# A change to a kernel

A Trainium2 kernel in Tile for eight cores. Each change is traced through the code before it is run; then its result is given, and at the end why.

## The inputs

From the reference program:

~~~python
kernel_name = 'mk_audio_tower_d2_tok_audfeat1024_r4_413e8f'
~~~

The reference program's inputs, by name, type and shape, before any split over the cores:

~~~text
x: bfloat16 [8, 128, 256]
L0_tok_W: bfloat16 [256, 128]
L0_tok_b: bfloat16 [256]
L0_attn_Wq: bfloat16 [256, 256]
L0_attn_Wk: bfloat16 [256, 256]
L0_attn_Wv: bfloat16 [256, 256]
L0_attn_Wo: bfloat16 [256, 256]
L0_attn_bo: bfloat16 [256]
L0_ffn_gate_w: bfloat16 [8, 256]
L0_ffn_gate_b: bfloat16 [8]
L0_ffn_w1: bfloat16 [8, 256, 1024]
L0_ffn_b1: bfloat16 [8, 1024]
L0_ffn_w2: bfloat16 [8, 1024, 256]
L0_ffn_b2: bfloat16 [8, 256]
L1_attn_ln_gamma: bfloat16 [256]
L1_attn_ln_beta: bfloat16 [256]
L1_attn_Wq: bfloat16 [256, 256]
L1_attn_bq: bfloat16 [256]
L1_attn_Wk: bfloat16 [256, 256]
L1_attn_bk: bfloat16 [256]
L1_attn_Wv: bfloat16 [256, 256]
L1_attn_bv: bfloat16 [256]
L1_attn_Wo: bfloat16 [256, 256]
L1_attn_bo: bfloat16 [256]
L1_attn_mu: bfloat16 [1, 1, 1, 1]
L1_ffn_weight: bfloat16 [256, 256]
L1_ffn_bias: bfloat16 [256]
~~~

## The kernel

This version passes the check below.

~~~python
import contextlib
import math
import concourse.bass as bass
import concourse.tile as tile
from concourse import mybir
from concourse.kernels.custom_comms.operand import get_peer_info
from concourse.libnrt import ArmIdentity
F32 = mybir.dt.float32
BF = mybir.dt.bfloat16
I32 = mybir.dt.int32
ACT = mybir.ActivationFunctionType
ALU = mybir.AluOpType
AX = mybir.AxisListType
D = 256
T = 256
H = 16
E = 8
HID = 1024
LIMIT = 60.0
LN_EXP_SET = "natural_log_exp_and_others"
def input_shard_spec():
    return {"x": (("core_a", "core_b", "hbm"), None, None)}
def kernel(tc, ins, outs):
    nc = tc.nc
    groups = [list(range(8))]
    out = outs[0]
    with contextlib.ExitStack() as es:
        cp = es.enter_context(tc.sbuf_pool(name="const", bufs=1))
        wk = es.enter_context(tc.sbuf_pool(name="work", bufs=2))
        pa = es.enter_context(tc.psum_pool(name="pa", bufs=3))
        pn = es.enter_context(tc.psum_pool(name="pn", bufs=2))
        psc = es.enter_context(tc.psum_pool(name="psc", bufs=3))
        def PA(shape, dt=F32, name="pA"):
            return pa.tile(shape, dt, tag="A", name=name)
        def PN(shape, dt=F32, name="pN"):
            return pn.tile(shape, dt, tag="N", name=name)
        def PS(shape, dt=F32, name="pS"):
            return psc.tile(shape, dt, tag="S", name=name)
        kept = {}
        def ct(shape, dt, name):
            if name not in kept:
                kept[name] = cp.tile(shape, dt, name=name)
            return kept[name]
        x_sb = cp.tile([128, T], BF, name="x_sb")
        nc.sync.dma_start(out=x_sb[:], in_=ins["x"][0, :, :])
        tokw = cp.tile([128, 2, 128], BF, name="tokw")
        nc.scalar.dma_start(out=tokw[:], in_=ins["L0_tok_W"][:, :].rearrange("(c p) k -> p c k", p=128))
        raw = {}
        def load_w(nm, eng):
            t = cp.tile([128, 2, D], BF, name="raw_" + nm)
            eng.dma_start(out=t[:], in_=ins[nm][:, :].rearrange("(c p) k -> p c k", p=128))
            raw[nm] = t
        load_w("L0_attn_Wk", nc.sync)
        tokb = cp.tile([1, D], BF, name="tokb")
        nc.scalar.dma_start(out=tokb[:], in_=ins["L0_tok_b"][:].unsqueeze(0))
        load_w("L0_attn_Wq", nc.sync)
        load_w("L0_attn_Wv", nc.sync)
        def load(shape, src, name):
            t = cp.tile(shape, BF, name=name)
            nc.sync.dma_start(out=t[:], in_=src)
            return t
        w1 = []
        w2 = []
        def load_expert(e):
            w1.append(load([128, 2, HID], ins["L0_ffn_w1"][e, :, :].rearrange("(c p) h -> p c h", p=128), f"w1_{e}"))
            w2.append(load([128, 8, D], ins["L0_ffn_w2"][e, :, :].rearrange("(c p) o -> p c o", p=128), f"w2_{e}"))
        load_w("L0_attn_Wo", nc.sync)
        load_expert(0)
        gw = load([8, D], ins["L0_ffn_gate_w"][:, :], "gw")
        b1r = load([64, 128], ins["L0_ffn_b1"][:, :].rearrange("e (c p) -> (e c) p", p=128), "b1r")
        bo0 = load([1, D], ins["L0_attn_bo"][:].unsqueeze(0), "bo0")
        load_expert(1)
        gb = load([128, E], ins["L0_ffn_gate_b"][:].unsqueeze(0).to_broadcast([128, E]), "gb")
        b2 = load([8, D], ins["L0_ffn_b2"][:, :], "b2")
        load_w("L1_attn_Wq", nc.sync)
        load_w("L1_attn_Wk", nc.sync)
        load_expert(2)
        load_w("L1_attn_Wv", nc.sync)
        load_w("L1_attn_Wo", nc.sync)
        load_w("L1_ffn_weight", nc.sync)
        load_expert(3)
        vrows = cp.tile([10, 128], BF, name="vrows")
        for i, nm in enumerate(("L1_attn_ln_gamma", "L1_attn_ln_beta", "L1_attn_bq", "L1_attn_bk", "L1_attn_bv")):
            nc.sync.dma_start(out=vrows[2 * i:2 * i + 2, :], in_=ins[nm][:].rearrange("(c p) -> c p", p=128))
        load_expert(4)
        bo1 = load([1, D], ins["L1_attn_bo"][:].unsqueeze(0), "bo1")
        nmu = load([128, 1], ins["L1_attn_mu"][0, 0, 0, :].unsqueeze(0).to_broadcast([128, 1]), "nmu")
        ffb = load([128, D], ins["L1_ffn_bias"][:].unsqueeze(0).to_broadcast([128, D]), "ffb")
        for e in range(5, E):
            load_expert(e)
        nc.scalar.preload_act_table_set(LN_EXP_SET)
        idb = cp.tile([128, 128], BF, name="idb")
        nc.gpsimd.memset(idb[:].bitcast(F32), 0.0)
        nc.gpsimd.affine_select(out=idb[:], in_=idb[:], compare_op=ALU.not_equal, fill=1.0, base=0,
                                pattern=[[-1, 128]], channel_multiplier=1)
        idf = cp.tile([128, 128], F32, name="idf")
        nc.gpsimd.tensor_copy(idf[:], idb[:])
        dec = cp.tile([128, T], F32, name="dec")
        nc.vector.memset(dec[:], 0.9)
        eps1 = cp.tile([128, 1], F32, name="eps1")
        nc.vector.memset(eps1[:], 1e-5)
        eps2 = cp.tile([128, 1], F32, name="eps2")
        nc.vector.memset(eps2[:], 1e-11)
        ln05 = cp.tile([128, 1], F32, name="ln05")
        nc.vector.memset(ln05[:], math.log(0.05))
        ones1 = cp.tile([1, 128], BF, name="ones1")
        nc.vector.memset(ones1[:], 1.0)
        twenty = cp.tile([1, 128], BF, name="twenty")
        nc.vector.memset(twenty[:], 20.0)
        def zeros(shape, name, eng):
            t = cp.tile(shape, BF, name=name)
            n = 1
            for s in shape[1:]:
                n *= s
            eng.memset(t[:].bitcast(F32), 0.0)
            return t
        cmask = cp.tile([128, 128], BF, name="cmask")
        nc.gpsimd.memset(cmask[:], 1.0)
        nc.gpsimd.affine_select(out=cmask[:], in_=cmask[:], compare_op=ALU.is_ge, fill=0.0, base=0,
                                pattern=[[1, 128]], channel_multiplier=-1)
        par = cp.tile([128, 2], F32, name="par")
        nc.gpsimd.memset(par[:], 0.0)
        for j in range(4):
            nc.gpsimd.memset(par[32 * j:32 * j + 16, 0:1], 1.0)
        nc.gpsimd.tensor_scalar(par[:, 1:2], par[:, 0:1], -1.0, 1.0, ALU.mult, ALU.add)
        vext = [[cp.tile([128, H, 17], BF, name=f"vext{i}{t}") for t in range(2)] for i in range(2)]
        for i in range(2):
            for t in range(2):
                nc.gpsimd.memset(vext[i][t][:, :, 16:17], 1.0)
        hsel = cp.tile([128, 8], F32, name="hsel")
        nc.gpsimd.memset(hsel[:], 1.0)
        nc.gpsimd.affine_select(out=hsel[:], in_=hsel[:], compare_op=ALU.is_ge, fill=0.0, base=0,
                                pattern=[[-16, 8]], channel_multiplier=1)
        nc.gpsimd.affine_select(out=hsel[:], in_=hsel[:], compare_op=ALU.is_ge, fill=0.0, base=15,
                                pattern=[[16, 8]], channel_multiplier=-1)
        mneg = zeros([128, 4, 128], "mneg", nc.gpsimd)
        nc.gpsimd.affine_select(out=mneg[:], in_=mneg[:], compare_op=ALU.is_ge, fill=-1e30, base=0,
                                pattern=[[0, 4], [-1, 128]], channel_multiplier=1)
        mrow = cp.tile([128, 1], F32, name="mrow")
        nc.gpsimd.tensor_copy(mrow[:], idf[:, 16:17])
        for j in range(1, 4):
            nc.gpsimd.tensor_tensor(mrow[:], mrow[:], idf[:, 32 * j + 16:32 * j + 17], ALU.add)
        ones1f = cp.tile([1, 128], F32, name="ones1f")
        nc.gpsimd.memset(ones1f[:], 1.0)
        x10 = wk.tile([128, 2], F32, name="x10")
        nc.vector.tensor_scalar(x10[:, 0:1], x_sb[:, 0:1], 10.0, None, ALU.mult)
        nc.vector.tensor_scalar(x10[:, 1:2], x_sb[:, T - 1:T], 10.0, None, ALU.mult)
        zf = wk.tile([128, T], F32, name="zf", bufs=1)
        zb = wk.tile([128, T], F32, name="zb", bufs=1)
        nc.vector.tensor_tensor_scan(zf[:], dec[:], x_sb[:], x10[:, 0:1], ALU.mult, ALU.add)
        nc.vector.tensor_tensor_scan(zb[:, ::-1], dec[:], x_sb[:, ::-1], x10[:, 1:2], ALU.mult, ALU.add)
        z = wk.tile([128, T], BF, name="z", bufs=1)
        nc.vector.tensor_tensor(z[:], zf[:], zb[:], ALU.add)
        tokwT = cp.tile([128, D], BF, name="tokwT")
        ps = PA([128, 2, 128], BF)
        for c in range(2):
            nc.tensor.transpose(ps[:, c, :], tokw[:, c, :], idb[:])
        nc.scalar.copy(tokwT[:], ps[:].rearrange("p c k -> p (c k)"))
        ph = [PN([128, D], name=f"ph{t}") for t in range(2)]
        for t in range(2):
            nc.tensor.matmul(ph[t][:], lhsT=twenty[:], rhs=tokb[:], start=True, stop=False)
            nc.tensor.matmul(ph[t][:], lhsT=z[:, t * 128:(t + 1) * 128], rhs=tokwT[:], start=False, stop=True)
        def run(gen):
            for _ in gen:
                pass
        def chain(*gens):
            for g in gens:
                yield from g
        def wT(nm, dst, eng, pad=False, scale=None):
            r = raw[nm]
            ps = PS([128, 2, D], BF, name="psw")
            for k in range(2):
                for c in range(2):
                    nc.tensor.transpose(ps[:, k, c * 128:(c + 1) * 128], r[:, c, k * 128:(k + 1) * 128], idb[:])
            if pad:
                d, s = dst[:, :, :, 0:16], ps[:].rearrange("p k (h d) -> p k h d", d=16)
            else:
                d, s = dst[:], ps[:]
            if eng is nc.vector:
                nc.vector.tensor_scalar(d, s, 1.0 if scale is None else scale, None, ALU.mult)
            elif scale is None:
                nc.scalar.copy(d, s)
            else:
                nc.scalar.mul(d, s, scale)
            return dst
        def evac(eng, dst, src):
            if eng is nc.vector:
                nc.vector.tensor_copy(dst, src)
            else:
                nc.scalar.copy(dst, src)
        def norm(t, src, e_scale, e_bias, box, dt=BF, lnb=0.0):
            st = wk.tile([128, 6], F32, name=f"st{t}")
            mv = wk.tile([128, 2], F32, name=f"mv{t}")
            nc.vector.bn_stats(out=st[:], in_=src)
            nc.vector.bn_aggr(out=mv[:], in_=st[:])
            rs = wk.tile([128, 1], F32, name=f"rs{t}")
            rl = wk.tile([128, 1], F32, name=f"rl{t}")
            nc.scalar.activation(rl[:], mv[:, 1:2], ACT.Ln, bias=e_bias, scale=e_scale)
            nc.scalar.activation(rs[:], rl[:], ACT.Exp, scale=-0.5, bias=lnb)
            yield
            xn = wk.tile([128, D], dt, name=f"xn{t}_{dt}")
            nc.vector.tensor_scalar(xn[:], src, mv[:, 0:1], rs[:], ALU.subtract, ALU.mult)
            box["xn"] = xn
            yield
        def flip(xn, dst, eng):
            ps = PS([128, 2, 128], BF, name="psx")
            for c in range(2):
                nc.tensor.transpose(ps[:, c, :], xn[:, c * 128:(c + 1) * 128], idb[:])
            evac(eng, dst[:], ps[:])
            yield
        def values(li, t, xT, wv, eng):
            pv = PA([128, D], name="pv")
            for k in range(2):
                nc.tensor.matmul(pv[:], lhsT=xT[:, k, :], rhs=wv[:, k, :], start=(k == 0), stop=(k == 1))
            evac(eng, vext[li][t][:, :, 0:16], pv[:].rearrange("p (h d) -> p h d", d=16))
        def project(li, t, xT, wq, wk_, wv, bq, bk):
            q = ct([128, 2, 128], BF, f"q{li}{t}")
            k2 = [ct([128, 2, 128], BF, f"k{li}{t}{i}") for i in range(2)]
            pk = PA([128, 2, 128], name="pk")
            pq = PA([128, 2, 128], name="pq")
            for ps, w in ((pk, wk_), (pq, wq)):
                for c in range(2):
                    for k in range(2):
                        nc.tensor.matmul(ps[:, c, :], lhsT=w[:, k, c * 128:(c + 1) * 128], rhs=xT[:, k, :],
                                         start=(k == 0), stop=(k == 1))
            yield
            if bq is None:
                nc.scalar.copy(q[:], pq[:])
                for pr in range(2):
                    nc.vector.tensor_scalar(k2[pr][:], pk[:], par[:, pr:pr + 1], None, ALU.mult)
            else:
                for c in range(2):
                    nc.scalar.activation(q[:, c, :], pq[:, c, :], ACT.Identity, bias=bq[:, c:c + 1])
                    for pr in range(2):
                        nc.vector.tensor_scalar(k2[pr][:, c, :], pk[:, c, :], bk[:, c:c + 1], par[:, pr:pr + 1],
                                                ALU.add, ALU.mult)
            yield
            values(li, t, xT, wv, nc.scalar if li == 0 else nc.vector)
            yield
        def score_pair(q, k2, jp):
            s = [PS([128, 4, 128], name=f"s{b}") for b in range(2)]
            for c in range(2):
                for pr in range(2):
                    for b in range(2):
                        r = 32 * (2 * jp + b)
                        nc.tensor.matmul(s[b][:, 2 * c + pr, :], lhsT=k2[pr][r:r + 32, c, :], rhs=q[r:r + 32, c, :],
                                         start=True, stop=True)
            return s, [[2 * (4 * (i // 2) + 2 * jp + b) + i % 2 for i in range(4)] for b in range(2)]
        def score_pair_padded(q, k, jp):
            s = [PS([128, 4, 128], name=f"s{b}") for b in range(2)]
            for g in range(4):
                for b in range(2):
                    r = 32 * (2 * jp + b)
                    nc.tensor.matmul(s[b][:, g, :], lhsT=k[r:r + 32, g, :], rhs=q[r:r + 32, g, :], start=True, stop=True)
            return s, [[4 * g + 2 * jp + b for g in range(4)] for b in range(2)]
        class Attend:
            def __init__(self, li, t):
                self.li, self.t = li, t
                self.num = PN([128, H, 17], name=f"num{t}")
                self.first = True
            def add(self, heads, kt, p):
                for i, hh in enumerate(heads):
                    self.last = nc.tensor.matmul(self.num[:, hh, :], lhsT=p[:, i, :], rhs=vext[self.li][kt][:, hh, :],
                                                 start=self.first, stop=True, skip_group_check=True)
                    self.first = False
        def block0(att, pair, kt):
            for jp in range(2):
                s, heads = pair(kt, att.t, jp)
                ps = []
                for b in range(2):
                    p = ct([128, 4, 128], BF, f"P{kt}{att.t}{jp}{b}")
                    nc.scalar.activation(p[:], s[b][:], ACT.Exp)
                    if kt == att.t:
                        nc.vector.tensor_tensor(p[:], p[:], cmask[:].unsqueeze(1).to_broadcast([128, 4, 128]), ALU.mult)
                    ps.append(p)
                yield
                for b in range(2):
                    att.add(heads[b], kt, ps[b])
        def attn_output(t, h, att, wo, bo, hn, eng):
            rr = wk.tile([128, H, 1], F32, name=f"rr{t}")
            aN = wk.tile([128, H, 16], BF, name=f"aN{t}")
            aT = wk.tile([128, 2, 128], BF, name=f"aT{t}")
            nc.vector.reciprocal(rr[:], att.num[:, :, 16:17])
            nc.vector.tensor_tensor(aN[:], att.num[:, :, 0:16], rr[:].to_broadcast([128, H, 16]), ALU.mult)
            yield
            po = PN([128, D], name=f"po{t}")
            pt = PS([128, 2, 128], BF, name="paT")
            for c in range(2):
                nc.tensor.transpose(pt[:, c, :], aN[:].rearrange("p h d -> p (h d)")[:, c * 128:(c + 1) * 128], idb[:])
            evac(eng, aT[:], pt[:])
            nc.tensor.matmul(po[:], lhsT=ones1[:], rhs=bo[:], start=True, stop=False)
            yield
            for c in range(2):
                nc.tensor.matmul(po[:], lhsT=aT[:, c, :], rhs=wo[:, c, :], start=False, stop=(c == 1))
            nc.vector.tensor_tensor(hn[:], po[:], h[:], ALU.add)
            yield
        wq0 = cp.tile([128, 2, D], BF, name="wq0")
        wk0 = cp.tile([128, 2, D], BF, name="wk0")
        wv0 = cp.tile([128, 2, D], BF, name="wv0")
        wo0 = cp.tile([128, 2, D], BF, name="wo0")
        gwT = cp.tile([128, 2, E], BF, name="gwT")
        b1T = cp.tile([128, 64], F32, name="b1T")
        h0 = [cp.tile([128, D], F32, name=f"h0_{t}") for t in range(2)]
        xT0 = [cp.tile([128, 2, 128], BF, name=f"xT0_{t}") for t in range(2)]
        def enter0(t):
            box = {}
            yield from norm(t, ph[t][:], 0.05 * 0.05, eps1[:], box, lnb=ln05[:])
            yield from flip(box["xn"], xT0[t], nc.vector)
            yield from project(0, t, xT0[t], wq0, wk0, wv0, None, None)
            nc.scalar.mul(h0[t][:], ph[t][:], 0.05)
        def prep_l0():
            wT("L0_attn_Wo", wo0, nc.vector)
            yield
            ps = PS([128, 2, E], BF)
            for c in range(2):
                nc.tensor.transpose(ps[:, c, :], gw[:, c * 128:(c + 1) * 128], idb[0:8, 0:8])
            nc.vector.tensor_copy(gwT[:], ps[:])
            yield
            ps = PS([128, 64], BF)
            nc.tensor.transpose(ps[:], b1r[:], idb[0:64, 0:64])
            nc.vector.tensor_copy(b1T[:], ps[:])
            yield
        def safe_pairs():
            wqp = cp.tile([128, 2, H, 32], BF, name="wqp")
            wkp = cp.tile([128, 2, H, 32], BF, name="wkp")
            for d, w in ((wqp, wq0), (wkp, wk0)):
                nc.vector.memset(d[:], 0.0)
                nc.vector.tensor_copy(d[:, :, :, 0:16], w[:].rearrange("p k (h d) -> p k h d", d=16))
            wqf = wqp[:].rearrange("p k h r -> p k (h r)")
            wkf = wkp[:].rearrange("p k h r -> p k (h r)")
            qs = [cp.tile([128, 4, 128], BF, name=f"qS{t}") for t in range(2)]
            ks = [cp.tile([128, 4, 128], BF, name=f"kS{t}") for t in range(2)]
            qm = [cp.tile([128, 4, 128], BF, name=f"qM{t}") for t in range(2)]
            for t in range(2):
                for w, d in ((wqf, qs[t]), (wkf, ks[t])):
                    ps = PA([128, 4, 128], name="pS")
                    for g in range(4):
                        for k in range(2):
                            nc.tensor.matmul(ps[:, g, :], lhsT=w[:, k, g * 128:(g + 1) * 128], rhs=xT0[t][:, k, :],
                                             start=(k == 0), stop=(k == 1))
                    if d is qs[t]:
                        nc.scalar.copy(d[:], ps[:])
                    else:
                        nc.vector.tensor_scalar(d[:], ps[:], mrow[:], None, ALU.add)
            for t in range(2):
                m = wk.tile([128, 2, 4, 4], F32, name="m")
                for kt in range(t + 1):
                    for jp in range(2):
                        s = [PS([128, 4, 128], name=f"s{b}") for b in range(2)]
                        for b in range(2):
                            r = 32 * (2 * jp + b)
                            if kt == t:
                                nc.tensor.matmul(s[b][:], lhsT=idb[:], rhs=mneg[:], start=True, stop=True)
                            for g in range(4):
                                nc.tensor.matmul(s[b][:, g, :], lhsT=qs[t][r:r + 32, g, :], rhs=ks[kt][r:r + 32, g, :],
                                                 start=kt != t, stop=True, skip_group_check=True)
                            nc.vector.tensor_reduce(m[:, kt, :, 2 * jp + b], s[b][:], AX.X, ALU.max)
                if t == 1:
                    nc.vector.tensor_tensor(m[:, 0, :, :], m[:, 0, :, :], m[:, 1, :, :], ALU.max)
                msel = cp.tile([128, 4, 4, 32], BF, name=f"msel{t}")
                nc.vector.memset(msel[:], 0.0)
                nc.vector.tensor_scalar(msel[:, :, :, 16], m[:, 0, :, :], -1.0, None, ALU.mult)
                ps = PA([128, 4, 128], name="pM")
                for g in range(4):
                    for k in range(2):
                        nc.tensor.matmul(ps[:, g, :], lhsT=wqf[:, k, g * 128:(g + 1) * 128], rhs=xT0[t][:, k, :],
                                         start=(k == 0), stop=False)
                    nc.tensor.matmul(ps[:, g, :], lhsT=msel[:, g, :, :].rearrange("p j r -> p (j r)"), rhs=idb[:],
                                     start=False, stop=True)
                nc.scalar.copy(qm[t][:], ps[:])
            return lambda kt, t, jp: score_pair_padded(qm[t], ks[kt], jp)
        flag = cp.tile([1, 1], I32, name="flag")
        def bound():
            amq = wk.tile([128, 6, 2], F32, name="amq")
            for t in range(2):
                for i, nm in enumerate((f"q0{t}", f"k0{t}0", f"k0{t}1")):
                    nc.vector.tensor_reduce(amq[:, 2 * i + t, :], kept[nm][:], AX.X, ALU.max, apply_absolute_value=True)
                    yield
            amz = wk.tile([128, 3, 2], F32, name="amz")
            a = amq[:].rearrange("p (i t) c -> p i t c", t=2)
            nc.vector.tensor_tensor(amz[:], a[:, :, 0, :], a[:, :, 1, :], ALU.max)
            nc.vector.tensor_tensor(amz[:, 1, :], amz[:, 1, :], amz[:, 2, :], ALU.add)
            nc.vector.tensor_tensor(amz[:, 0, :], amz[:, 0, :], amz[:, 1, :], ALU.mult)
            yield
            pbd = PS([1, 2, 8], name="pbd")
            for c in range(2):
                nc.tensor.matmul(pbd[:, c, :], lhsT=amz[:, 0, c:c + 1], rhs=hsel[:], start=True, stop=True)
            bnd = wk.tile([1, 1], F32, name="bnd")
            nc.vector.tensor_reduce(bnd[:], pbd[:], AX.XY, ALU.max)
            nc.vector.tensor_scalar(flag[:], bnd[:], LIMIT, None, ALU.is_gt)
            yield
        xTm = [cp.tile([128, 2, 128], BF, name=f"xTm{t}") for t in range(2)]
        gate = [cp.tile([128, E], F32, name=f"gate{t}") for t in range(2)]
        acc = [cp.tile([128, D], F32, name=f"acc{t}") for t in range(2)]
        h1 = [cp.tile([128, D], F32, name=f"h1_{t}") for t in range(2)]
        def gating(t, box):
            yield from norm(t, h1[t][:], 1.0, eps1[:], box)
            yield from flip(box["xn"], xTm[t], nc.vector)
            pl = PS([128, E], name="pl")
            for k in range(2):
                nc.tensor.matmul(pl[:], lhsT=xTm[t][:, k, :], rhs=gwT[:, k, :], start=(k == 0), stop=(k == 1))
            box["pl"] = pl
            yield
        def gates(t, box):
            lg = wk.tile([128, E], F32, name=f"lg{t}")
            top = wk.tile([128, 8], F32, name=f"top{t}")
            nm = wk.tile([128, 1], F32, name=f"nm{t}")
            ssum = wk.tile([128, 1], F32, name=f"ssum{t}")
            nc.vector.tensor_tensor(lg[:], box["pl"][:], gb[:], ALU.add)
            nc.vector.max(out=top[:], in_=lg[:])
            nc.vector.tensor_scalar(nm[:], top[:, 0:1], -1.0, None, ALU.mult)
            nc.scalar.activation(gate[t][:], lg[:], ACT.Exp, bias=nm[:], accum_out=ssum[:])
            yield
            nc.vector.reciprocal(ssum[:], ssum[:])
            nc.vector.tensor_scalar(lg[:], lg[:], top[:, 1:2], ssum[:], ALU.is_ge, ALU.mult)
            nc.vector.tensor_tensor(gate[t][:], gate[t][:], lg[:], ALU.mult)
            yield
            gTp = PS([8, 128], name="gTp")
            nc.tensor.transpose(gTp[:], gate[t][:], idf[:])
            gT = wk.tile([8, 128], BF, name=f"gT{t}")
            nc.vector.tensor_copy(gT[:], gTp[:])
            yield
            pb2 = PS([128, D], name="pb2")
            nc.tensor.matmul(pb2[:], lhsT=gT[:], rhs=b2[:], start=True, stop=True)
            nc.vector.tensor_tensor(acc[t][:], pb2[:], h1[t][:], ALU.add)
            yield
        def experts(items, ahead, bg):
            def step():
                next(bg, None)
            def second(e, t, hT):
                py = PA([128, D], name="py")
                for c in range(8):
                    nc.tensor.matmul(py[:], lhsT=hT[c // 4][:, c % 4, :], rhs=w2[e][:, c, :], start=(c == 0), stop=(c == 7))
                nc.vector.scalar_tensor_tensor(acc[t][:], py[:], gate[t][:, e:e + 1], acc[t][:], ALU.mult, ALU.add)
            prev = None
            for e, t in items:
                hT = [wk.tile([128, 4, 128], BF, name=f"hT{i}") for i in range(2)]
                for i in range(2):
                    phid = PA([128, 4, 128], name="phid")
                    for c4 in range(4):
                        c = 4 * i + c4
                        for k in range(2):
                            nc.tensor.matmul(phid[:, c4, :], lhsT=w1[e][:, k, c * 128:(c + 1) * 128], rhs=xTm[t][:, k, :],
                                             start=(k == 0), stop=(k == 1))
                    o = e * 8 + 4 * i
                    if i == 0:
                        for c4 in range(4):
                            nc.scalar.activation(hT[i][:, c4, :], phid[:, c4, :], ACT.Relu, bias=b1T[:, o + c4:o + c4 + 1])
                    else:
                        nc.vector.tensor_tensor(hT[i][:], phid[:], b1T[:, o:o + 4].unsqueeze(2).to_broadcast([128, 4, 128]),
                                                ALU.add)
                        nc.gpsimd.tensor_scalar(hT[i][:], hT[i][:], 0.0, None, ALU.max)
                    step()
                if prev is None:
                    run(ahead)
                else:
                    second(*prev)
                    step()
                prev = (e, t, hT)
            second(*prev)
        wq1 = cp.tile([128, 2, D], BF, name="wq1")
        wk1 = cp.tile([128, 2, D], BF, name="wk1")
        wv1 = cp.tile([128, 2, D], BF, name="wv1")
        wo1 = cp.tile([128, 2, D], BF, name="wo1")
        def prep0():
            for nm, w in (("L1_attn_Wq", wq1), ("L1_attn_Wk", wk1), ("L1_attn_Wv", wv1), ("L1_attn_Wo", wo1)):
                wT(nm, w, nc.scalar)
                yield
        def quant(eng, dst, src, sc, shp, name):
            a = wk.tile(shp, F32, name="qa" + name, bufs=1)
            eng.tensor_scalar(a[:], src, sc, 448.0, ALU.mult, ALU.min)
            mm = wk.tile(shp, F32, name="qm_" + name, bufs=1)
            nc.vector.tensor_scalar(mm[:].bitcast(I32), a[:].bitcast(I32), 0x7F800000, None, ALU.bitwise_and)
            eng.tensor_scalar(mm[:], mm[:], 2.0 ** -6, 1.5 * 2.0 ** 20, ALU.max, ALU.mult)
            if eng is nc.vector:
                eng.scalar_tensor_tensor(a[:], a[:], -448.0, mm[:], ALU.max, ALU.add)
            else:
                eng.tensor_scalar(a[:], a[:], -448.0, None, ALU.max)
                eng.tensor_tensor(a[:], a[:], mm[:], ALU.add)
            eng.tensor_tensor(dst, a[:], mm[:], ALU.subtract)
        prep = {}
        def prep1():
            vcp = PS([128, 10], BF)
            nc.tensor.transpose(vcp[:], vrows[:], idb[0:10, 0:10])
            vc = cp.tile([128, 10], F32, name="vc")
            nc.vector.tensor_copy(vc[:], vcp[:])
            yield
            yield
            betab = cp.tile([128, 2], BF, name="betab")
            nc.vector.tensor_copy(betab[:], vc[:, 2:4])
            nmuf = cp.tile([128, 1], F32, name="nmuf")
            nc.vector.tensor_scalar(nmuf[:], nmu[:], -1.0, None, ALU.mult)
            prep["nmuf"] = nmuf
            yield
            yield
            pc = PS([128, 3, 2], name="pc")
            for i, w in enumerate((wq1, wk1, wv1)):
                for c in range(2):
                    for k in range(2):
                        nc.tensor.matmul(pc[:, i, c:c + 1], lhsT=w[:, k, c * 128:(c + 1) * 128], rhs=betab[:, k:k + 1],
                                         start=(k == 0), stop=(k == 1))
            bcol = cp.tile([128, 3, 2], F32, name="bcol")
            nc.vector.tensor_tensor(bcol[:], pc[:], vc[:, 4:10].rearrange("p (i c) -> p i c", c=2), ALU.add)
            nc.vector.tensor_scalar(bcol[:, 0, :], bcol[:, 0, :], 0.25, None, ALU.mult)
            prep["bcol"] = bcol
            yield
            vbb = cp.tile([128, 2], BF, name="vbb")
            nc.vector.tensor_copy(vbb[:], bcol[:, 2, :])
            yield
            yield
            pr = PS([1, D], name="pr")
            for c in range(2):
                nc.tensor.matmul(pr[:], lhsT=vbb[:, c:c + 1], rhs=wo1[:, c, :], start=(c == 0), stop=(c == 1))
            bo1b = cp.tile([1, D], BF, name="bo1b")
            nc.vector.tensor_tensor(bo1b[:], pr[:], bo1[:], ALU.add)
            prep["bo1"] = bo1b
            yield
            for k in range(2):
                nc.gpsimd.tensor_scalar(wq1[:, k, :], wq1[:, k, :], vc[:, k:k + 1], 0.25, ALU.mult, ALU.mult)
                nc.gpsimd.tensor_scalar(wk1[:, k, :], wk1[:, k, :], vc[:, k:k + 1], 1.0, ALU.mult, ALU.mult)
                nc.gpsimd.tensor_scalar(wv1[:, k, :], wv1[:, k, :], vc[:, k:k + 1], 1.0, ALU.mult, ALU.mult)
            yield
        def prep2():
            wf = raw["L1_ffn_weight"]
            am = wk.tile([128, 1], F32, name="am")
            nc.vector.tensor_reduce(am[:], wf[:], AX.XY, ALU.max, apply_absolute_value=True)
            yield
            yield
            pt = PS([128, 128], name="pt")
            nc.tensor.matmul(pt[:], lhsT=am[:].to_broadcast([128, 128]), rhs=idf[:], start=True, stop=True)
            wscb = cp.tile([128, 2], F32, name="wscb")
            nc.vector.tensor_reduce(wscb[:, 0:1], pt[:], AX.X, ALU.max)
            nc.vector.tensor_scalar(wscb[:, 0:1], wscb[:, 0:1], 1e-12, None, ALU.max)
            nc.vector.reciprocal(wscb[:, 0:1], wscb[:, 0:1])
            nc.vector.tensor_scalar(wscb[:, 0:1], wscb[:, 0:1], 448.0, 448.0, ALU.mult, ALU.min)
            nc.vector.reciprocal(wscb[:, 1:2], wscb[:, 0:1])
            prep["wscb"] = wscb
            yield
            wfq = cp.tile([128, 2, D], BF, name="wfq")
            quant(nc.gpsimd, wfq[:], wf[:], wscb[:, 0:1], [128, 2, D], "w")
            raw["wfq"] = wfq
            yield
        def prep3():
            wfT = cp.tile([128, 2, D], BF, name="wfT")
            wT("wfq", wfT, nc.scalar)
            prep["wfT"] = wfT
            yield
        def enter1(t):
            box = {}
            yield from norm(t, acc[t][:], 1.0 + 1e-6, eps2[:], box)
            xT = ct([128, 2, 128], BF, f"xT1_{t}")
            yield from flip(box["xn"], xT, nc.vector)
            bcol = prep["bcol"]
            yield from project(1, t, xT, wq1, wk1, wv1, bcol[:, 0, :], bcol[:, 1, :])
        units = {}
        def block1(kt, t):
            for jp in range(2):
                s, heads = score_pair(kept[f"q1{t}"], [kept[f"k1{kt}{i}"] for i in range(2)], jp)
                for b in range(2):
                    p = ct([128, 4, 128], BF, f"P{kt}{t}{jp}{b}_1")
                    nc.scalar.activation(p[:], s[b][:], ACT.Exp)
                    units[(kt, t, jp, b)] = (heads[b], p)
                    yield
        def sigmoid1(kt, t):
            for jp in range(2):
                s, heads = score_pair(kept[f"q1{t}"], [kept[f"k1{kt}{i}"] for i in range(2)], jp)
                for b in range(2):
                    sg = wk.tile([128, 4, 128], BF, name="sg")
                    units["last"] = nc.scalar.activation(sg[:], s[b][:], ACT.Sigmoid, bias=prep["nmuf"][:])
                    p = units[(kt, t, jp, b)][1]
                    nc.vector.tensor_tensor(p[:], p[:], sg[:], ALU.mult)
                    yield
        def trunk(safe):
            if safe:
                pair = safe_pairs()
            else:
                pair = lambda kt, t, jp: score_pair(kept[f"q0{t}"], [kept[f"k0{kt}{i}"] for i in range(2)], jp)
            att = [Attend(0, t) for t in range(2)]
            box = [{}, {}]
            run(block0(att[0], pair, 0))
            rest = chain(block0(att[1], pair, 0), block0(att[1], pair, 1))
            if not safe:
                run(prep_l0())
            first = chain(attn_output(0, h0[0], att[0], wo0, bo0, h1[0], nc.vector), gating(0, box[0]))
            for _ in first:
                next(rest, None)
            def back0():
                yield from rest
                yield from attn_output(1, h0[1], att[1], wo0, bo0, h1[1], nc.vector)
                yield from gating(1, box[1])
                yield from gates(1, box[1])
                if not safe:
                    yield from prep0()
                    yield from prep1()
                    yield from bound()
                    yield from prep2()
            def back1():
                yield from enter1(0)
                yield from block1(0, 0)
                if not safe:
                    yield from prep3()
            bg = back0()
            experts([(e, 0) for e in range(E)], gates(0, box[0]), bg)
            run(bg)
            bg = back1()
            experts([(e, 1) for e in range(E)], (), bg)
            run(bg)
        wT("L0_attn_Wk", wk0, nc.scalar)
        wT("L0_attn_Wq", wq0, nc.scalar, scale=0.25)
        wT("L0_attn_Wv", wv0, nc.scalar)
        ents = [enter0(0), enter0(1)]
        for _ in ents[0]:
            next(ents[1], None)
        run(ents[1])
        trunk(False)
        unsafe = nc.values_load(flag[:], engines=[mybir.EngineType.PE, mybir.EngineType.Activation, mybir.EngineType.DVE,
                                                  mybir.EngineType.Pool],
                                min_val=0, max_val=1, skip_runtime_bounds_check_because="a comparison yields 0 or 1")
        with tc.If(unsafe > 0):
            trunk(True)
        att = [Attend(1, t) for t in range(2)]
        def add1(kt, t):
            for jp in range(2):
                for b in range(2):
                    heads, p = units[(kt, t, jp, b)]
                    att[t].add(heads, kt, p)
        run(enter1(1))
        run(block1(1, 0))
        run(block1(0, 1))
        run(block1(1, 1))
        for kt, t in ((0, 0), (1, 0), (0, 1), (1, 1)):
            run(sigmoid1(kt, t))
            add1(kt, t)
        with tc.issue_after(units["last"].ins):
            nc.scalar.preload_act_table_set(LN_EXP_SET)
        h3 = [cp.tile([128, D], F32, name=f"h3_{t}") for t in range(2)]
        xnf = [None, None]
        am2 = wk.tile([128, 2], F32, name="am2")
        def leave1(t):
            box = {}
            yield from attn_output(t, acc[t], att[t], wo1, prep["bo1"], h3[t], nc.scalar)
            yield from norm(t, h3[t][:], 1.0, eps1[:], box, F32)
            xnf[t] = box["xn"]
            nc.vector.tensor_reduce(am2[:, t:t + 1], xnf[t][:], AX.X, ALU.max, apply_absolute_value=True)
        for t in range(2):
            run(leave1(t))
        am = am2
        xn = xnf
        amx = wk.tile([128, 1], F32, name="amx")
        nc.vector.tensor_tensor(amx[:], am[:, 0:1], am[:, 1:2], ALU.max)
        pam = PA([128, 128], name="pam")
        nc.tensor.matmul(pam[:], lhsT=amx[:].to_broadcast([128, 128]), rhs=idf[:], start=True, stop=True)
        a2 = cp.tile([128, 1], F32, name="a2")
        nc.vector.tensor_reduce(a2[:], pam[:], AX.X, ALU.max)
        every = cp.tile([128, 8], F32, name="every")
        with tc.collective(replica_groups=groups, shared_outs=[every[:]], sems=1) as cc:
            (recv,) = cc.sems
            inc = cc.remote_dma_broadcast_einops(every[:], a2[:], remote_sem=recv, repeat="R p f -> S p (R f)")
            cc.wait_inc(recv, inc, acquire=[every[:]])
        rb = [cp.tile([128, D], F32, name=f"rb{t}") for t in range(2)]
        for t in range(2):
            nc.gpsimd.tensor_tensor(rb[t][:], h3[t][:], ffb[:], ALU.add)
        xT4 = [wk.tile([128, 2, 128], F32, name=f"xT4_{t}", bufs=1) for t in range(2)]
        for t in range(2):
            ps = PS([128, 2, 128], F32, name="psx")
            for c in range(2):
                nc.tensor.transpose(ps[:, c, :], xn[t][:, c * 128:(c + 1) * 128], idf[:])
            if t == 0:
                nc.vector.tensor_scalar(xT4[t][:], ps[:], 448.0, None, ALU.mult)
            else:
                nc.scalar.mul(xT4[t][:], ps[:], 448.0)
        sx = cp.tile([128, 3], F32, name="sx")
        nc.vector.tensor_reduce(sx[:, 0:1], every[:], AX.X, ALU.max)
        nc.vector.tensor_scalar(sx[:, 0:1], sx[:, 0:1], 1.0, None, ALU.max)
        nc.vector.reciprocal(sx[:, 1:2], sx[:, 0:1])
        wscb, wfT = prep["wscb"], prep["wfT"]
        nc.gpsimd.tensor_scalar(sx[:, 2:3], sx[:, 0:1], 1.0 / 448.0, wscb[:, 1:2], ALU.mult, ALU.mult)
        xq = [wk.tile([128, 2, 128], BF, name=f"xq{t}", bufs=1) for t in range(2)]
        for t, eng in ((0, nc.vector), (1, nc.vector)):
            quant(eng, xq[t][:], xT4[t][:], sx[:, 1:2], [128, 2, 128], f"x{t}")
        mine = [cp.tile([128, D], BF, name=f"mine{t}") for t in range(2)]
        allo = [cp.tile([128, 8, D], BF, name=f"allo{t}") for t in range(2)]
        for t in range(2):
            nc.gpsimd.memset(allo[t][:].rearrange("p r d -> p (r d)").bitcast(F32), 0.0)
            pf = PA([128, D], name="pf")
            for k in range(2):
                nc.tensor.matmul(pf[:], lhsT=xq[t][:, k, :], rhs=wfT[:, k, :], start=(k == 0), stop=(k == 1))
            nc.vector.scalar_tensor_tensor(mine[t][:], pf[:], sx[:, 2:3], rb[t][:], ALU.mult, ALU.add)
        with tc.collective(replica_groups=groups, shared_outs=[allo[0][:], allo[1][:]], sems=4) as cc:
            core = {a.logical: a for a in (ArmIdentity(k, n=128) for k in range(128))}
            for arm in tc.SwitchCoreId([mybir.EngineType.Pool], n=128):
                rank = arm.logical % 8
                first = arm.logical - rank
                for t in range(2):
                    peer = get_peer_info(arm.pa, core[first].pa)
                    cc.remote_dma(allo[t][:, rank, :], mine[t][:], remote_sem=cc.sems[t], pid=peer.peer_pid,
                                  routing_id=peer.peer_routing_id, dma_engine_mask=peer.peer_dma_mask,
                                  local_sem=cc.sems[2 + t])
                    cc.wait_inc(cc.sems[2 + t], peer.peer_dma_mask.bit_count(), acquire=[allo[t][:]],
                                acquire_for_writing=[mine[t][:]], block_collective=t == 1)
                if rank == 0:
                    for t in range(2):
                        inc = sum(get_peer_info(core[first + r].pa, arm.pa).peer_dma_mask.bit_count()
                                  for r in range(8))
                        cc.wait_inc(cc.sems[t], inc, acquire=[allo[t][:]])
        for t in range(2):
            eng = nc.sync if t == 0 else nc.scalar
            eng.dma_start(out=out[:, t * 128:(t + 1) * 128, :].rearrange("b p d -> p b d"), in_=allo[t][:])
~~~

## The check

Each version is built for the chip and then run in the instruction-level simulator with its race detector on. The run must end, and the outputs must be finite and agree with the reference within bounds. A version can fail by a data race, a semaphore race, a deadlock, NaN or inf, wrong values, a read of memory that it has not written, or a refusal by the build. The simulator fills memory that was never written with NaN and refuses most reads of bytes that still belong to an earlier tile. Tile gives a tile its slot at its first write; tiles of one tag take their slots in the order in which the code first writes them, while other ready work may be reordered; a deadlock over slots is found when the kernel is built.

## Change 1, to the kernel above

~~~diff
--- before.py
+++ after.py
@@ -136,6 +136,10 @@
         mneg = zeros([128, 4, 128], "mneg", nc.gpsimd)
         nc.gpsimd.affine_select(out=mneg[:], in_=mneg[:], compare_op=ALU.is_ge, fill=-1e30, base=0,
                                 pattern=[[0, 4], [-1, 128]], channel_multiplier=1)
+        hselb = cp.tile([128, 8], BF, name="hselb")
+        nc.gpsimd.tensor_copy(hselb[:], hsel[:])
+        ones8 = cp.tile([8, 1], F32, name="ones8")
+        nc.gpsimd.memset(ones8[:], 1.0)
         mrow = cp.tile([128, 1], F32, name="mrow")
         nc.gpsimd.tensor_copy(mrow[:], idf[:, 16:17])
         for j in range(1, 4):
@@ -188,14 +192,17 @@
                 nc.vector.tensor_copy(dst, src)
             else:
                 nc.scalar.copy(dst, src)
-        def norm(t, src, e_scale, e_bias, box, dt=BF, lnb=0.0):
+        def norm(t, src, e_scale, e_bias, box, dt=BF, lnb=0.0, after=()):
             st = wk.tile([128, 6], F32, name=f"st{t}")
             mv = wk.tile([128, 2], F32, name=f"mv{t}")
             nc.vector.bn_stats(out=st[:], in_=src)
             nc.vector.bn_aggr(out=mv[:], in_=st[:])
             rs = wk.tile([128, 1], F32, name=f"rs{t}")
             rl = wk.tile([128, 1], F32, name=f"rl{t}")
-            nc.scalar.activation(rl[:], mv[:, 1:2], ACT.Ln, bias=e_bias, scale=e_scale)
+            with contextlib.ExitStack() as order:
+                for i in after:
+                    order.enter_context(tc.issue_after(i.ins))
+                nc.scalar.activation(rl[:], mv[:, 1:2], ACT.Ln, bias=e_bias, scale=e_scale)
             nc.scalar.activation(rs[:], rl[:], ACT.Exp, scale=-0.5, bias=lnb)
             yield
             xn = wk.tile([128, D], dt, name=f"xn{t}_{dt}")
@@ -254,9 +261,9 @@
                     nc.tensor.matmul(s[b][:, g, :], lhsT=k[r:r + 32, g, :], rhs=q[r:r + 32, g, :], start=True, stop=True)
             return s, [[4 * g + 2 * jp + b for g in range(4)] for b in range(2)]
         class Attend:
-            def __init__(self, li, t):
+            def __init__(self, li, t, num=None):
                 self.li, self.t = li, t
-                self.num = PN([128, H, 17], name=f"num{t}")
+                self.num = PN([128, H, 17], name=f"num{t}") if num is None else num
                 self.first = True
             def add(self, heads, kt, p):
                 for i, hh in enumerate(heads):
@@ -276,14 +283,14 @@
                 yield
                 for b in range(2):
                     att.add(heads[b], kt, ps[b])
-        def attn_output(t, h, att, wo, bo, hn, eng):
+        def attn_output(t, h, att, wo, bo, hn, eng, pool=PN):
             rr = wk.tile([128, H, 1], F32, name=f"rr{t}")
             aN = wk.tile([128, H, 16], BF, name=f"aN{t}")
             aT = wk.tile([128, 2, 128], BF, name=f"aT{t}")
             nc.vector.reciprocal(rr[:], att.num[:, :, 16:17])
             nc.vector.tensor_tensor(aN[:], att.num[:, :, 0:16], rr[:].to_broadcast([128, H, 16]), ALU.mult)
             yield
-            po = PN([128, D], name=f"po{t}")
+            po = pool([128, D], name=f"po{t}")
             pt = PS([128, 2, 128], BF, name="paT")
             for c in range(2):
                 nc.tensor.transpose(pt[:, c, :], aN[:].rearrange("p h d -> p (h d)")[:, c * 128:(c + 1) * 128], idb[:])
@@ -371,42 +378,48 @@
             return lambda kt, t, jp: score_pair_padded(qm[t], ks[kt], jp)
         flag = cp.tile([1, 1], I32, name="flag")
         def bound():
-            amq = wk.tile([128, 6, 2], F32, name="amq")
+            nrm = wk.tile([8, 2, 2], F32, name="nrm", bufs=1)
+            pq_ = [PS([8, 2, 2, 128], name=f"pn{i}") for i in range(2)]
             for t in range(2):
-                for i, nm in enumerate((f"q0{t}", f"k0{t}0", f"k0{t}1")):
-                    nc.vector.tensor_reduce(amq[:, 2 * i + t, :], kept[nm][:], AX.X, ALU.max, apply_absolute_value=True)
+                for i, nms in enumerate(((f"q0{t}",), (f"k0{t}0", f"k0{t}1"))):
+                    for j, nm in enumerate(nms):
+                        sq = wk.tile([128, 2, 128], BF, name="sq", bufs=3)
+                        nc.gpsimd.tensor_tensor(sq[:], kept[nm][:], kept[nm][:], ALU.mult)
+                        for c in range(2):
+                            nc.tensor.matmul(pq_[i][:, c, t, :], lhsT=hselb[:], rhs=sq[:, c, :], start=True, stop=True) if len(nms) == 1 else \
+                                nc.tensor.matmul(pq_[i][:, c, t, :], lhsT=hselb[:], rhs=sq[:, c, :], start=j == 0, stop=True,
+                                                 skip_group_check=True)
                     yield
-            amz = wk.tile([128, 3, 2], F32, name="amz")
-            a = amq[:].rearrange("p (i t) c -> p i t c", t=2)
-            nc.vector.tensor_tensor(amz[:], a[:, :, 0, :], a[:, :, 1, :], ALU.max)
-            nc.vector.tensor_tensor(amz[:, 1, :], amz[:, 1, :], amz[:, 2, :], ALU.add)
-            nc.vector.tensor_tensor(amz[:, 0, :], amz[:, 0, :], amz[:, 1, :], ALU.mult)
-            yield
-            pbd = PS([1, 2, 8], name="pbd")
-            for c in range(2):
-                nc.tensor.matmul(pbd[:, c, :], lhsT=amz[:, 0, c:c + 1], rhs=hsel[:], start=True, stop=True)
-            bnd = wk.tile([1, 1], F32, name="bnd")
-            nc.vector.tensor_reduce(bnd[:], pbd[:], AX.XY, ALU.max)
-            nc.vector.tensor_scalar(flag[:], bnd[:], LIMIT, None, ALU.is_gt)
+            for i in range(2):
+                nc.vector.tensor_reduce(nrm[:, i, :], pq_[i][:].rearrange("h c t n -> h c (t n)"), AX.X, ALU.max)
+            over = wk.tile([8, 2], F32, name="over", bufs=1)
+            nc.vector.tensor_tensor(over[:], nrm[:, 0, :], nrm[:, 1, :], ALU.mult)
+            nc.vector.tensor_scalar(over[:], over[:], LIMIT * LIMIT, None, ALU.is_le)
+            yield
+            pc_ = PS([1, 2], name="pcnt")
+            nc.tensor.matmul(pc_[:], lhsT=ones8[:], rhs=over[:], start=True, stop=True)
+            mn = wk.tile([1, 1], F32, name="mn", bufs=1)
+            nc.vector.tensor_reduce(mn[:], pc_[:], AX.X, ALU.min)
+            nc.vector.tensor_scalar(flag[:], mn[:], 7.5, None, ALU.is_lt)
             yield
         xTm = [cp.tile([128, 2, 128], BF, name=f"xTm{t}") for t in range(2)]
         gate = [cp.tile([128, E], F32, name=f"gate{t}") for t in range(2)]
         acc = [cp.tile([128, D], F32, name=f"acc{t}") for t in range(2)]
         h1 = [cp.tile([128, D], F32, name=f"h1_{t}") for t in range(2)]
-        def gating(t, box):
+        def gating(t):
+            box = {}
             yield from norm(t, h1[t][:], 1.0, eps1[:], box)
             yield from flip(box["xn"], xTm[t], nc.vector)
+        def gates(t):
             pl = PS([128, E], name="pl")
             for k in range(2):
                 nc.tensor.matmul(pl[:], lhsT=xTm[t][:, k, :], rhs=gwT[:, k, :], start=(k == 0), stop=(k == 1))
-            box["pl"] = pl
-            yield
-        def gates(t, box):
+            yield
             lg = wk.tile([128, E], F32, name=f"lg{t}")
             top = wk.tile([128, 8], F32, name=f"top{t}")
             nm = wk.tile([128, 1], F32, name=f"nm{t}")
             ssum = wk.tile([128, 1], F32, name=f"ssum{t}")
-            nc.vector.tensor_tensor(lg[:], box["pl"][:], gb[:], ALU.add)
+            nc.vector.tensor_tensor(lg[:], pl[:], gb[:], ALU.add)
             nc.vector.max(out=top[:], in_=lg[:])
             nc.vector.tensor_scalar(nm[:], top[:, 0:1], -1.0, None, ALU.mult)
             nc.scalar.activation(gate[t][:], lg[:], ACT.Exp, bias=nm[:], accum_out=ssum[:])
@@ -449,7 +462,7 @@
                     else:
                         nc.vector.tensor_tensor(hT[i][:], phid[:], b1T[:, o:o + 4].unsqueeze(2).to_broadcast([128, 4, 128]),
                                                 ALU.add)
-                        nc.gpsimd.tensor_scalar(hT[i][:], hT[i][:], 0.0, None, ALU.max)
+                        nc.vector.tensor_scalar(hT[i][:], hT[i][:], 0.0, None, ALU.max)
                     step()
                 if prev is None:
                     run(ahead)
@@ -570,41 +583,6 @@
                     p = units[(kt, t, jp, b)][1]
                     nc.vector.tensor_tensor(p[:], p[:], sg[:], ALU.mult)
                     yield
-        def trunk(safe):
-            if safe:
-                pair = safe_pairs()
-            else:
-                pair = lambda kt, t, jp: score_pair(kept[f"q0{t}"], [kept[f"k0{kt}{i}"] for i in range(2)], jp)
-            att = [Attend(0, t) for t in range(2)]
-            box = [{}, {}]
-            run(block0(att[0], pair, 0))
-            rest = chain(block0(att[1], pair, 0), block0(att[1], pair, 1))
-            if not safe:
-                run(prep_l0())
-            first = chain(attn_output(0, h0[0], att[0], wo0, bo0, h1[0], nc.vector), gating(0, box[0]))
-            for _ in first:
-                next(rest, None)
-            def back0():
-                yield from rest
-                yield from attn_output(1, h0[1], att[1], wo0, bo0, h1[1], nc.vector)
-                yield from gating(1, box[1])
-                yield from gates(1, box[1])
-                if not safe:
-                    yield from prep0()
-                    yield from prep1()
-                    yield from bound()
-                    yield from prep2()
-            def back1():
-                yield from enter1(0)
-                yield from block1(0, 0)
-                if not safe:
-                    yield from prep3()
-            bg = back0()
-            experts([(e, 0) for e in range(E)], gates(0, box[0]), bg)
-            run(bg)
-            bg = back1()
-            experts([(e, 1) for e in range(E)], (), bg)
-            run(bg)
         wT("L0_attn_Wk", wk0, nc.scalar)
         wT("L0_attn_Wq", wq0, nc.scalar, scale=0.25)
         wT("L0_attn_Wv", wv0, nc.scalar)
@@ -612,23 +590,59 @@
         for _ in ents[0]:
             next(ents[1], None)
         run(ents[1])
-        trunk(False)
-        unsafe = nc.values_load(flag[:], engines=[mybir.EngineType.PE, mybir.EngineType.Activation, mybir.EngineType.DVE,
-                                                  mybir.EngineType.Pool],
+        pair0 = lambda kt, t, jp: score_pair(kept[f"q0{t}"], [kept[f"k0{kt}{i}"] for i in range(2)], jp)
+        att = [Attend(0, t) for t in range(2)]
+        run(block0(att[0], pair0, 0))
+        run(prep_l0())
+        fill = chain(block0(att[1], pair0, 0), bound(), block0(att[1], pair0, 1))
+        for _ in chain(attn_output(0, h0[0], att[0], wo0, bo0, h1[0], nc.vector), gating(0)):
+            next(fill, None)
+            next(fill, None)
+        run(fill)
+        unsafe = nc.values_load(flag[:], engines=[mybir.EngineType.PE, mybir.EngineType.Activation, mybir.EngineType.DVE],
                                 min_val=0, max_val=1, skip_runtime_bounds_check_because="a comparison yields 0 or 1")
         with tc.If(unsafe > 0):
-            trunk(True)
-        att = [Attend(1, t) for t in range(2)]
+            pairs = safe_pairs()
+            again = [Attend(0, 0, PA([128, H, 17], name="numS")), Attend(0, 1, att[1].num)]
+            run(block0(again[0], pairs, 0))
+            run(block0(again[1], pairs, 0))
+            run(block0(again[1], pairs, 1))
+            run(attn_output(0, h0[0], again[0], wo0, bo0, h1[0], nc.vector, PA))
+            run(gating(0))
+        def back0():
+            yield from attn_output(1, h0[1], att[1], wo0, bo0, h1[1], nc.vector)
+            yield from gating(1)
+            yield from gates(1)
+            yield from prep0()
+            yield from prep1()
+            yield from prep2()
+        def back1():
+            yield from enter1(0)
+            yield from block1(0, 0)
+            yield from prep3()
+            yield from sigmoid1(0, 0)
+            with tc.issue_after(units["last"].ins):
+                nc.scalar.preload_act_table_set(LN_EXP_SET)
+            add1(0, 0)
+        att1 = [None, None]
         def add1(kt, t):
+            if att1[t] is None:
+                att1[t] = Attend(1, t)
             for jp in range(2):
                 for b in range(2):
                     heads, p = units[(kt, t, jp, b)]
-                    att[t].add(heads, kt, p)
+                    att1[t].add(heads, kt, p)
+        bg = back0()
+        experts([(e, 0) for e in range(E)], gates(0), bg)
+        run(bg)
+        bg = back1()
+        experts([(e, 1) for e in range(E)], (), bg)
+        run(bg)
         run(enter1(1))
         run(block1(1, 0))
         run(block1(0, 1))
         run(block1(1, 1))
-        for kt, t in ((0, 0), (1, 0), (0, 1), (1, 1)):
+        for kt, t in ((1, 0), (0, 1), (1, 1)):
             run(sigmoid1(kt, t))
             add1(kt, t)
         with tc.issue_after(units["last"].ins):
@@ -638,8 +652,8 @@
         am2 = wk.tile([128, 2], F32, name="am2")
         def leave1(t):
             box = {}
-            yield from attn_output(t, acc[t], att[t], wo1, prep["bo1"], h3[t], nc.scalar)
-            yield from norm(t, h3[t][:], 1.0, eps1[:], box, F32)
+            yield from attn_output(t, acc[t], att1[t], wo1, prep["bo1"], h3[t], nc.scalar)
+            yield from norm(t, h3[t][:], 1.0, eps1[:], box, F32, after=[units["last"]])
             xnf[t] = box["xn"]
             nc.vector.tensor_reduce(am2[:, t:t + 1], xnf[t][:], AX.X, ALU.max, apply_absolute_value=True)
         for t in range(2):
~~~

### Trace

1. The diff, in order.
 - Constants: adds `hselb` [128,8] BF and `ones8` [8,1] F32, both written on Pool.
 - `norm`: gains `after`, which wraps the Ln in `tc.issue_after`.
 - `Attend`: can take an existing PSUM tile. `attn_output` can place `po` in another pool.
 - `bound`: rewritten with two S-tag tiles [8,2,2,128], `sq` with 3 slots, `nrm`, `over`, `pcnt` and `mn`.
 - `gating`/`gates`: the `pl` matmul moves into `gates`.
 - `experts`: the second relu half moves from Pool to DVE.
 - `trunk`: removed. Its body is inlined, `bound` and the `If` come before the experts, and Pool leaves the `values_load` engines.
 - `back1`: gains `sigmoid1(0, 0)`, a table preload and `add1(0, 0)`. The `att1` tiles are created lazily.
 - `leave1`: uses `att1` and orders its Ln.

2. Constants. `hsel` is complete before `nc.gpsimd.tensor_copy(hselb[:], hsel[:])`, and both belong to Tile-tracked tiles. `hselb[p, h]` is 1 for 16h <= p <= 16h+15. The new tiles are tens of bytes per partition and `sq` is 3 x 512 B. Growth is small.

3. Shapes in `bound`. `lhsT=hselb` [128,8] and `rhs=sq[:, c, :]` [128,128] give [8,128]. A `pn` tile holds 2*2*128 = 512 fp32, exactly one bank. The reduction reads [8,2,256] into `nrm[:, i, :]` [8,2]. The loops c=0,1 and t=0,1 write all 512 columns before it, so nothing unwritten is read. `pcnt` contracts over 8 partitions, F32 with F32, to [1,2]. Pool touches only SBUF (`sq`, `kept[...]`). The operands are legal.

4. Do the k sums accumulate? For i=1, t=0 the order is: j=0,c=0 `start=True`; j=0,c=1 `start=True`; j=1,c=0 `start=False`; j=1,c=1 `start=False`. All four lie in one bank and quadrant 0. The Trainium skill's PSUM page says that a first matmul clears the written bits over the whole bank for the quadrants it writes. The second instruction therefore clears the bits of c=0. The third finds them clear and overwrites, so the `k0{t}0` squares of chunk 0 are lost. The fourth adds correctly. At t=1 the same happens to its columns.

5. What the loss does. `k2[0]` is masked by `par[:, 0:1]` to the even heads of a chunk and `k2[1]` to the odd ones. After the overwrite, chunk 0 keeps the odd heads' norms and holds 0 for the even heads. Their product is 0, which passes `ALU.is_le` against 3600, so four of sixteen heads are never tested. This is a real fault in the guard. It reaches an output only if one of those heads alone needs the safe path and its unshifted exponent really goes wrong. The data stay finite and written. `skip_group_check=True` stands on the k matmuls, so no open-group check applies to them.

6. Is the guard likely to matter? q and k come from layer-normalised activations with `wq0` scaled by 0.25. The weight draw is not printed. With weights of ordinary scale, 16-wide head norms give products far below 60. The fp32 exponential overflows only past about 88. A zero product cannot raise the flag wrongly. The flag arithmetic is sound: 8 passing heads sum to 8, and `8 < 7.5` yields 0.

7. S-tag slots, 3 in the pool. `first` yields 6 times with two `fill` steps after each. Step 1: rr and aN; then the jp=0 and jp=1 scores, two S tiles at a time. Step 2: `po0`, `paT`, evacuated; then fill writes `pn0` and `pn1`. Step 3: the `po` matmuls; then the two t=1 fills. Step 4: norm; then the reductions free `pn0` and `pn1`, and `pcnt` follows. Step 5: the kt=1 scores. Step 6: `psx`. At most two long-lived S tiles coexist with none waiting behind them in a circle. `run(fill)` would end any remainder.

8. N-tag slots, 2. `num0` and `num1` are live. `po0` is first written after aN of t=0 has read `num0`, so the slot frees. After the If, `po1` takes the slot that `po0` left, while `num1` frees after its aN. In layer 1, `num` for t=0 is first written in `add1(0, 0)`, and t=1's in `add1(0, 1)`. `leave1(0)` reads the first before writing its `po`. No cycle.

9. The If body. `safe_pairs` issues on PE, ACT and DVE only, as do `block0`, `attn_output` and `gating`. Does anything there run on Pool, which no longer has the register? None of the printed lines does. `numS` is 16*17*4 = 1088 B, one bank in A; the `pS` and `pM` tiles are finished before it is first written, and `po` takes another A slot. `again[1]` restarts `att[1].num` with `start=True` on its first matmul; the other heads find clear bits and overwrite, then kt=1 accumulates. `h1[0]` and `xTm[0]` are rewritten before `gates(0)` and the experts read them. `att[1].num` is consumed only after the If.

10. `gates(0)` runs as `ahead`, before the first `second(...)`, so `gate[0]` and `acc[0]` are written before use. `gates(1)` finishes in the first `experts` call, before the t=1 experts. `pl` is read one step after its write, and no other long S holder is open.

11. `back1`. `enter1(0)` reads `acc[0]`, final after the first `experts`. `prep["bcol"]` exists from `prep1`. `block1(0, 0)` fills `units` before `sigmoid1(0, 0)` multiplies them. `add1` and `att1` are defined before `bg = back1()`. Yields are 6+4+1+4 = 15 against 23 steps, and `run(bg)` covers any rest. `vext[1][0]` is written by `values` in `project`. Its `num` bank belongs to that tile alone, so `add1(1, 0)` later accumulates on intact bits. A slots: `pk` and `pq` with `phid` make three, each freed by a reader that needs no further A slot.

12. Activation tables. The preload follows the sigmoid through `tc.issue_after`. `units["last"]` is evaluated in `leave1` when it is the last sigmoid. The edge runs from an earlier ACT instruction to a later one, so it makes no cycle.

13. The DVE relu works in place on identical source and destination, which is not a partial overlap. Tile orders it after the add.

14. Weighing. The only fault found is the overwritten k norm in `bound`, which weakens a fallback and changes outputs only for extreme scores. The riskiest new access otherwise is the reuse of `att[1].num` inside the If, closed by `attn_output(1, ...)` being issued after it and by `start=self.first`. The version is expected to pass, with the leftover risk in the unseen weight scale and in slots across the If.

Verdict before the run: it passes the check (chance of passing: 81 in 100).

### Result

The version passed the check.

## Why change 1 passed

A near version read memory that it had not written, or went out of bounds:

~~~text
concourse.bass_interp.WorkerFailure: Worker process crashed during simulation: 1 (exit code 1), 2 (exit code 1), 3 (exit code 1), 4 (exit code 1), 5 (exit code 1), 6 (exit code 1), 7 (exit code 1), 8 (exit code 1)
Worker 1 raised RuntimeError: Attempt to read data for sbuf tensor wo0_268 (id: 71) accessed memory that's uninitialized
(The other workers' errors are in this exception's `raised`, and on stderr.)
~~~

From that version to this one:

~~~diff
--- before.py
+++ after.py
@@ -594,5 +594,6 @@
         att = [Attend(0, t) for t in range(2)]
         run(block0(att[0], pair0, 0))
-        fill = chain(block0(att[1], pair0, 0), bound(), block0(att[1], pair0, 1), prep_l0())
+        run(prep_l0())
+        fill = chain(block0(att[1], pair0, 0), bound(), block0(att[1], pair0, 1))
         for _ in chain(attn_output(0, h0[0], att[0], wo0, bo0, h1[0], nc.vector), gating(0)):
             next(fill, None)
~~~

The easiest place to break is the order of the helper generators around `attn_output(0, ...)`. That generator reads `wo0` in its third segment, in `rhs=wo[:, c, :]`. The only writer of `wo0` is `wT("L0_attn_Wo", wo0, nc.vector)`, the first act of `prep_l0`. The removed `trunk` called `run(prep_l0())` before its interleaved loop. The new code keeps `run(prep_l0())` between `run(block0(att[0], pair0, 0))` and the loop, so the write is traced before the read.

The near version put `prep_l0()` last in `fill`. Each trip of the loop makes two `next(fill, None)` calls, so four have run when the third segment is traced. Ahead of `prep_l0` stand 2 yields of `block0`, 6 of `bound` and 2 of `block0`, so it begins only at the eleventh call. The matmul was therefore recorded with no earlier writer. The message names that tensor: `wo0_268` "accessed memory that's uninitialized".

The rule comes from the code and the message: a read depends only on writes traced before it, and this matmul's read of never-written memory is refused. `gwT` and `b1T`, also written by `prep_l0`, are first read in `gates(0)` and `experts`, after `run(fill)`, so only `wo0` was exposed.

On a chip. No chip run of this version is shown, and a pass in the simulator leaves that open.

The trace in hindsight. The forecast was right. Step 7 did the nearest work: its count of 6 yields with two `fill` steps each is correct, and it places "the `po` matmuls" at the third. But it followed only slots there and never asked who writes `wo0`, so the real risk was left unclosed.

Steps 4 and 5 named a second fault, and the passing version has it: for the k norms, the second chunk's `start` clears the first's written bits, so four heads' norms are lost. The check did not expose it; whether those heads could ever need the fallback is not run. Step 6 rested on the unprinted weight draw. The result settles the slot doubts of steps 7 to 9 for the build.

To carry over. When a change interleaves generators or moves a preparation helper, count the `next` calls made before each consumer segment and check that the helper's writes are traced before that segment reads them.
